# A change to a kernel

A Trainium2 kernel in Tile for eight cores. Each change is traced through the code before it is run; then its result is given, and at the end why.

## The inputs

From the reference program:

~~~python
kernel_name = 'mk_prb_d1_jaxref_r4_5f4b47'
~~~

The reference program's inputs, by name, type and shape, before any split over the cores:

~~~text
L0_attn_x: bfloat16 [4, 512, 512]
L0_attn_W_in: bfloat16 [512, 512]
L0_attn_W_out: bfloat16 [512, 512]
L0_attn_decay: bfloat16 [512]
L0_attn_bias: bfloat16 [512]
L0_ffn_wg_router: bfloat16 [32, 512]
L0_ffn_w_gate: bfloat16 [32, 512, 352]
L0_ffn_w_up: bfloat16 [32, 512, 352]
L0_ffn_w_down: bfloat16 [32, 352, 512]
L0_ffn_ws_gate: bfloat16 [512, 704]
L0_ffn_ws_up: bfloat16 [512, 704]
L0_ffn_ws_down: bfloat16 [704, 512]
~~~

## The kernel

This version passes the check below.

~~~python
import numpy as np
import ml_dtypes
import concourse.bass as bass
import concourse.tile as tile
from concourse import mybir
BF = mybir.dt.bfloat16
F32 = mybir.dt.float32
ALU = mybir.AluOpType
ACT = mybir.ActivationFunctionType
AX = mybir.AxisListType
D = 512
F = 352
E = 32
NEL = 4
FS = 704
W0 = 48
W1 = 64
OFF1 = 16
CAP = 80
BLK = 64
NM = 68
BIG = 3.0e38
FCH = [(0, 128), (128, 128), (256, 96)]
def input_shard_spec():
    return {"L0_attn_x": (("core_a", "core_b"), "hbm", None)}
def _tables():
    i = np.arange(128)
    ident = np.eye(128)
    upper = (i[:, None] <= i[None, :]).astype(np.float64)
    ones = np.ones((128, 128))
    consts = np.concatenate([ident, upper, ones], axis=1).astype(ml_dtypes.bfloat16)
    coef = np.zeros((8, 128, NM, 8), np.float32)
    for r in range(8):
        coef[r, :, :32, :r] = 1.0
        coef[r, :, 32:64, (r + 4) % 8] = 1.0
        if r % 2 == 1:
            coef[r, :, 64:, r - 1] = 1.0
    return consts, coef.reshape(8, 128, NM * 8)
def kernel(tc: tile.TileContext, ins: dict, outs: list) -> None:
    nc = tc.nc
    out = outs[0]
    consts_np, coef_np = _tables()
    consts_d = nc.inline_tensor(consts_np, name="consts_tab")
    coef_d = nc.inline_tensor(coef_np, name="coef_tab")
    ET = mybir.EngineType
    with (
        tc.tile_pool(name="sb", bufs=1) as sb,
        tc.tile_pool(name="work", bufs=3) as work,
        tc.tile_pool(name="acc", bufs=1, space=bass.MemoryType.PSUM) as accp,
        tc.tile_pool(name="ps", bufs=6, space=bass.MemoryType.PSUM) as psp,
        tc.manual_schedule(engines={ET.PE, ET.Activation, ET.DVE, ET.Pool, ET.SP}),
    ):
        def psum(shape, dt=F32):
            return psp.tile(shape, dt, name="pst", tag="pst")
        xs = [sb.tile([128, 8, 2, 4, CAP], BF, name=f"xs{k}", tag=f"xs{k}") for k in range(2)]
        xr = [sb.tile([128, 8, 2, 4, CAP], BF, name=f"xr{k}") for k in range(2)]
        meta = sb.tile([128, NM], F32, name="meta")
        metas = sb.tile([128, 8, NM], F32, name="metas")
        yr = [sb.tile([128, 5, D], BF, name=f"yr{k}") for k in range(NEL)]
        fin = [sb.tile([128, D], BF, name=f"fin{j}") for j in range(2)]
        allf = [sb.tile([128, 8, D], BF, name=f"allf{j}") for j in range(2)]
        with tc.collective(
            replica_groups=[list(range(8))],
            shared_outs=[t[:] for t in (*xr, metas, *yr, *allf)],
            sems=11,
        ) as cc:
            S_X, S_M, S_Y, S_F = cc.sems[0:2], cc.sems[2], cc.sems[3:9], cc.sems[9:11]
            x_sb = sb.tile([128, 2, D], BF, name="x_sb")
            con = sb.tile([128, 384], BF, name="con")
            wgr = sb.tile([32, D], BF, name="wgr")
            dec4 = sb.tile([4, 128], BF, name="dec4")
            bias = sb.tile([128, D], BF, name="bias")
            win = work.tile([128, 4, D], BF, name="win", tag="wio", bufs=1)
            wsg = sb.tile([128, 4, FS], BF, name="wsg", tag="wsg")
            wsu = sb.tile([128, 4, FS], BF, name="wsu", tag="wsu")
            coef = sb.tile([128, NM, 8], F32, name="coef")
            wsd = sb.tile([128, 6, D], BF, name="wsd")
            wout = work.tile([128, 4, D], BF, name="wout", tag="wio", bufs=1)
            wg = [sb.tile([128, 4, F], BF, name=f"wg{k}") for k in range(NEL - 1)]
            wu = [sb.tile([128, 4, F], BF, name=f"wu{k}") for k in range(NEL - 1)]
            wd = [sb.tile([128, 3, D], BF, name=f"wd{k}") for k in range(NEL - 1)]
            wgu3 = sb.tile([128, 2, 4, F], BF, name="wgu3", tag="wsg")
            wg.append(wgu3[:, 0])
            wu.append(wgu3[:, 1])
            wd.append(sb.tile([128, 3, D], BF, name="wd3", tag="wsu"))
            xv = ins["L0_attn_x"][0].rearrange("(j p) d -> p j d", p=128)
            nc.sync.dma_start(out=x_sb[:, 0], in_=xv[:, 0])
            nc.scalar.dma_start(out=con[:, 0:128], in_=consts_d[:, 0:128])
            nc.scalar.dma_start(out=wgr[:], in_=ins["L0_ffn_wg_router"][:, :])
            nc.sync.dma_start(out=x_sb[:, 1], in_=xv[:, 1])
            nc.scalar.dma_start(out=con[:, 128:384], in_=consts_d[:, 128:384])
            nc.sync.dma_start(out=win[:], in_=ins["L0_attn_W_in"][:, :].rearrange("(c p) d -> p c d", p=128))
            nc.sync.dma_start(out=dec4[:], in_=ins["L0_attn_decay"][:].rearrange("(c p) -> c p", p=128))
            nc.sync.dma_start(out=bias[:], in_=ins["L0_attn_bias"][:].rearrange("(o d) -> o d", o=1).to_broadcast([128, D]))
            nc.sync.dma_start(out=wsg[:], in_=ins["L0_ffn_ws_gate"][:, :].rearrange("(c p) f -> p c f", p=128))
            nc.sync.dma_start(out=wsu[:], in_=ins["L0_ffn_ws_up"][:, :].rearrange("(c p) f -> p c f", p=128))
            pid = nc.sync.partition_id()
            nc.sync.dma_start(
                out=coef[:],
                in_=coef_d[bass.ds(pid, 1), :, :].rearrange("o p (f r) -> p (o f) r", r=8),
            )
            def load_expert(k):
                nc.sync.dma_start(
                    out=wg[k][:],
                    in_=ins["L0_ffn_w_gate"][bass.ds(pid * NEL + k, 1), :, :].rearrange("o (c p) f -> p (o c) f", p=128),
                )
                nc.sync.dma_start(
                    out=wu[k][:],
                    in_=ins["L0_ffn_w_up"][bass.ds(pid * NEL + k, 1), :, :].rearrange("o (c p) f -> p (o c) f", p=128),
                )
                nc.sync.dma_start(
                    out=wd[k][:, 0:2, :],
                    in_=ins["L0_ffn_w_down"][bass.ds(pid * NEL + k, 1), 0:256, :].rearrange("o (c p) d -> p (o c) d", p=128),
                )
                nc.sync.dma_start(
                    out=wd[k][0:96, 2:3, :],
                    in_=ins["L0_ffn_w_down"][bass.ds(pid * NEL + k, 1), 256:352, :].rearrange("o p d -> p o d"),
                )
            nc.sync.dma_start(out=wsd[:, 0:5, :], in_=ins["L0_ffn_ws_down"][0:640, :].rearrange("(c p) d -> p c d", p=128))
            nc.sync.dma_start(out=wsd[0:64, 5, :], in_=ins["L0_ffn_ws_down"][640:704, :])
            nc.sync.dma_start(out=wout[:], in_=ins["L0_attn_W_out"][:, :].rearrange("(c p) d -> p c d", p=128))
            for k in range(NEL):
                load_expert(k)
            ident = con[:, 0:128]
            upper = con[:, 128:256]
            ones = con[:, 256:384]
            acc = [accp.tile([128, D], F32, name=f"acc{j}") for j in range(2)]
            wz = sb.tile([128, D], BF, name="wz")
            nc.vector.memset(wz[:], 0.0)
            def spin(n):
                for _ in range(n):
                    nc.tensor.matmul(acc[0][:, 0:256], lhsT=wz[:, 0:128], rhs=wz[:, 0:256], start=True, stop=True)
            spin(9)
            mhalf = sb.tile([128, 2], F32, name="mhalf")
            nc.gpsimd.memset(mhalf[:], -0.5)
            lx = sb.tile([128, 2, 34], F32, name="lx")
            nc.gpsimd.memset(lx[:, :, 32:34], BIG)
            io = [sb.tile([128, w, 16], BF, name=f"io{j}") for j, w in ((0, W0), (1, W1))]
            nc.gpsimd.iota(io[0][:], [[1, W0], [0, 16]], base=1, channel_multiplier=0, allow_small_or_imprecise_dtypes=True)
            warm = sb.tile([128, 2], F32, name="warm")
            nc.scalar.activation(out=warm[:], in_=mhalf[:], func=ACT.Tanh)
            st = sb.tile([128, 2, 6], F32, name="st")
            mv = sb.tile([128, 2, 2], F32, name="mv")
            for j in range(2):
                nc.vector.bn_stats(out=st[:, j, :], in_=x_sb[:, j, :])
            for j in range(2):
                nc.vector.bn_aggr(out=mv[:, j, :], in_=st[:, j, :])
            ve = sb.tile([128, 2], F32, name="ve")
            nc.vector.tensor_scalar(out=ve[:], in0=mv[:, :, 1], scalar1=1e-5, scalar2=None, op0=ALU.add)
            negm = sb.tile([128, 2], F32, name="negm")
            nc.vector.tensor_scalar(out=negm[:], in0=mv[:, :, 0], scalar1=-1.0, scalar2=None, op0=ALU.mult)
            rstd = sb.tile([128, 2], F32, name="rstd")
            nc.gpsimd.tensor_tensor(out=rstd[:], in0=ve[:], in1=mhalf[:], op=ALU.pow)
            nc.gpsimd.iota(io[1][:, 0:W0], [[1, W0], [0, 16]], base=OFF1 + 1, channel_multiplier=0, allow_small_or_imprecise_dtypes=True)
            nc.gpsimd.iota(io[1][:, W0:W1], [[-1, W1 - W0], [0, 16]], base=CAP, channel_multiplier=0, allow_small_or_imprecise_dtypes=True)
            xT_ps = [psum([128, 4, 128], BF) for j in range(2)]
            for c in range(4):
                nc.tensor.transpose(xT_ps[0][:, c, :], x_sb[:, 0, c * 128:(c + 1) * 128], ident)
            wr_ps = psum([128, 4, 32], BF)
            for c in range(4):
                nc.tensor.transpose(wr_ps[:, c, :], wgr[:, c * 128:(c + 1) * 128], con[0:32, 0:32])
            for c in range(4):
                nc.tensor.transpose(xT_ps[1][:, c, :], x_sb[:, 1, c * 128:(c + 1) * 128], ident)
            spin(3)
            xT = sb.tile([128, 2, 4, 128], BF, name="xT", tag="xT")
            wrT = sb.tile([128, 4, 32], BF, name="wrT")
            nc.scalar.copy(out=xT[:, 0], in_=xT_ps[0][:])
            nc.scalar.copy(out=wrT[:], in_=wr_ps[:])
            nc.vector.tensor_copy(out=xT[:, 1], in_=xT_ps[1][:])
            lg_ps = psum([128, 3, 32])
            for c in range(4):
                nc.tensor.matmul(lg_ps[:, 2, :], lhsT=ones, rhs=wrT[:, c, :], start=c == 0, stop=c == 3)
            for j in range(2):
                for c in range(4):
                    nc.tensor.matmul(lg_ps[:, j, :], lhsT=xT[:, j, c, :], rhs=wrT[:, c, :], start=c == 0, stop=c == 3)
            spin(5)
            cs = sb.tile([128, 32], F32, name="cs")
            nc.scalar.copy(out=cs[:], in_=lg_ps[:, 2, :])
            mx = sb.tile([128, 2, 8], F32, name="mx")
            rep = sb.tile([128, 2, 34], F32, name="rep")
            mask = sb.tile([128, 2, 32], BF, name="mask")
            for j in range(2):
                nc.vector.scalar_tensor_tensor(
                    out=lx[:, j, 0:32], in0=cs[:], scalar=negm[:, j:j + 1], in1=lg_ps[:, j, :], op0=ALU.mult, op1=ALU.add
                )
            for j in range(2):
                nc.vector.max(out=mx[:, j, :], in_=lx[:, j, :])
            for j in range(2):
                nc.vector.match_replace(out=rep[:, j, :], in_to_replace=mx[:, j, :], in_values=lx[:, j, :], imm_value=-BIG)
            for j in range(2):
                nc.vector.tensor_scalar(
                    out=mask[:, j, :].rearrange("p (q r k) -> p q r k", q=2, r=8),
                    in0=rep[:, j, 0:32].rearrange("p (r q k) -> p q r k", q=2, r=8),
                    scalar1=-BIG, scalar2=None, op0=ALU.is_equal,
                )
            xn = sb.tile([128, 2, D], BF, name="xn")
            for j in range(2):
                nc.vector.tensor_scalar(
                    out=xn[:, j, :], in0=x_sb[:, j, :], scalar1=mv[:, j, 0:1], scalar2=rstd[:, j:j + 1],
                    op0=ALU.subtract, op1=ALU.mult,
                )
            winT = sb.tile([128, 4, D], BF, name="winT", tag="wT")
            def turn_win(c):
                tp = psum([128, 4, 128], BF)
                for e in range(4):
                    nc.tensor.transpose(tp[:, e, :], win[:, e, c * 128:(c + 1) * 128], ident)
                nc.scalar.copy(out=winT[:, c, :], in_=tp[:].rearrange("p e q -> p (e q)"))
            turn_win(0)
            turn_win(1)
            pc_ps = psum([128, 2, 2, 32])
            nc.tensor.matmul(pc_ps[:, 0], lhsT=upper, rhs=mask[:], start=True, stop=True)
            nc.tensor.matmul(pc_ps[:, 1], lhsT=ones, rhs=mask[:], start=True, stop=True)
            turn_win(2)
            turn_win(3)
            xnT = sb.tile([128, 4, 256], BF, name="xnT")
            xnT_pss = []
            for j in range(2):
                xnT_ps = psum([128, 4, 128], BF)
                for c in range(4):
                    nc.tensor.transpose(xnT_ps[:, c, :], xn[:, j, c * 128:(c + 1) * 128], ident)
                xnT_pss.append(xnT_ps)
            nc.scalar.copy(out=xnT[:, :, 0:128], in_=xnT_pss[0][:])
            dec_ps = psum([128, 4], BF)
            nc.tensor.transpose(dec_ps[:], dec4[:], con[0:4, 0:4])
            pc = sb.tile([128, 2, 2, 32], F32, name="pc")
            nc.vector.tensor_copy(out=pc[:], in_=pc_ps[:])
            incl, cnt = pc[:, 0], pc[:, 1]
            v = sb.tile([128, 2, 32], BF, name="v")
            so1 = sb.tile([128, 32], F32, name="so1")
            nc.vector.scalar_tensor_tensor(out=so1[:], in0=cnt[:, 0, :], scalar=float(OFF1), in1=incl[:, 1, :], op0=ALU.max, op1=ALU.add)
            nc.vector.tensor_tensor(out=v[:, 0, :], in0=incl[:, 0, :], in1=mask[:, 0, :], op=ALU.mult)
            nc.vector.tensor_tensor(out=v[:, 1, :], in0=so1[:], in1=mask[:, 1, :], op=ALU.mult)
            nc.vector.tensor_copy(out=xnT[:, :, 128:256], in_=xnT_pss[1][:])
            P = [[sb.tile([128, w, 16], BF, name=f"P{j}{pr}") for j, w in ((0, W0), (1, W1))] for pr in range(2)]
            for pr in range(2):
                for j, w in ((0, W0), (1, W1)):
                    nc.vector.tensor_tensor(
                        out=P[pr][j][:], in0=io[j][:],
                        in1=v[:, j, pr * 16:pr * 16 + 16].unsqueeze(1).to_broadcast([128, w, 16]),
                        op=ALU.is_equal,
                    )
            pj = sb.tile([128, 4, 256], F32, name="pj")
            for e in range(4):
                pp = psum([128, 256])
                for c in range(4):
                    nc.tensor.matmul(pp[:], lhsT=winT[:, c, e * 128:(e + 1) * 128], rhs=xnT[:, c, :], start=c == 0, stop=c == 3)
                nc.scalar.copy(out=pj[:, e, :], in_=pp[:])
            th = sb.tile([128, 4], F32, name="th")
            nc.scalar.activation(out=th[:], in_=dec_ps[:], func=ACT.Tanh, scale=0.5)
            dk = sb.tile([128, 4], F32, name="dk")
            nc.gpsimd.tensor_scalar(out=dk[:], in0=th[:], scalar1=0.5, scalar2=0.5, op0=ALU.mult, op1=ALU.add)
            omd = sb.tile([128, 4], F32, name="omd")
            nc.gpsimd.tensor_scalar(out=omd[:], in0=th[:], scalar1=-0.5, scalar2=0.5, op0=ALU.mult, op1=ALU.add)
            slow = sb.tile([128, 2, D], F32, name="slow")
            for j in range(2):
                nc.gpsimd.tensor_tensor(out=slow[:, j, :], in0=x_sb[:, j, :], in1=bias[:], op=ALU.add)
            for e in range(4):
                sloc = work.tile([128, 256], F32, name="sloc", bufs=2)
                nc.vector.tensor_tensor_scan(
                    out=sloc[:], data0=dk[:, e:e + 1].to_broadcast([128, 256]), data1=pj[:, e, :],
                    initial=0.0, op0=ALU.mult, op1=ALU.add,
                )
                nc.vector.tensor_copy(out=meta[:, 64 + e:65 + e], in_=sloc[:, 255:256])
            nc.vector.tensor_tensor(out=meta[:, 0:32], in0=cnt[:, 0, :], in1=cnt[:, 1, :], op=ALU.add)
            nc.vector.scalar_tensor_tensor(out=meta[:, 32:64], in0=cnt[:, 0, :], scalar=float(OFF1), in1=cnt[:, 1, :], op0=ALU.max, op1=ALU.add)
            cc.remote_dma_broadcast_einops(metas[:], meta[:], remote_sem=S_M, repeat="R p f -> S p R f")
            cc.wait_inc(S_M, 16, acquire=[metas[:]])
            def gather(pr, engines):
                n = 0
                for ke in range(2):
                    po = psum([128, 4, 8, 16])
                    for c in range(4):
                        a0 = xn[:, 0, c * 128:(c + 1) * 128]
                        a1 = xn[:, 1, c * 128:(c + 1) * 128]
                        p0, p1 = (P[pr][j][:].rearrange("p s (r k) -> p r k s", r=8)[:, :, ke] for j in range(2))
                        pm = psum([128, 8, BLK])
                        nc.tensor.matmul(pm[:, :, 0:16], lhsT=a0, rhs=p0[:, :, 0:16], start=True, stop=True)
                        nc.tensor.matmul(pm[:, :, 16:48], lhsT=a0, rhs=p0[:, :, 16:48], start=True, stop=False)
                        nc.tensor.matmul(pm[:, :, 16:48], lhsT=a1, rhs=p1[:, :, 0:32], start=False, stop=True)
                        nc.tensor.matmul(pm[:, :, 48:64], lhsT=a1, rhs=p1[:, :, 32:48], start=True, stop=True)
                        nc.tensor.matmul(po[:, c], lhsT=a1, rhs=p1[:, :, 48:64], start=True, stop=True)
                        (nc.scalar.copy if engines[n % len(engines)] == "a" else nc.vector.tensor_copy)(out=xs[pr][:, :, ke, c, 0:BLK], in_=pm[:])
                        n += 1
                    (nc.scalar.copy if engines[n % len(engines)] == "a" else nc.vector.tensor_copy)(
                        out=xs[pr][:, :, ke, :, BLK:CAP].rearrange("p r c s -> p c r s"), in_=po[:])
                    n += 1
                cc.remote_dma_broadcast_einops(
                    xr[pr][:].rearrange("p r k c s -> p r (k c s)"),
                    xs[pr][:].rearrange("p r k c s -> p r (k c s)"),
                    remote_sem=S_X[pr], rearrange="R p S f -> S p R f",
                )
                cc.wait_inc(S_X[pr], 16, acquire=[xr[pr][:]])
            gather(0, "ad")
            gather(1, "ad")
            nb = sb.tile([128, 2], F32, name="nb")
            nc.vector.scalar_tensor_tensor(out=nb[:], in0=mx[:, :, 2], scalar=-1.0, in1=rstd[:], op0=ALU.mult, op1=ALU.mult)
            ex = sb.tile([128, 2, 32], F32, name="ex")
            zs = sb.tile([128, 2], F32, name="zs")
            for j in range(2):
                nc.scalar.activation(
                    out=ex[:, j, :].rearrange("p (q r k) -> p q r k", q=2, r=8),
                    in_=lx[:, j, 0:32].rearrange("p (r q k) -> p q r k", q=2, r=8),
                    func=ACT.Exp, bias=nb[:, j:j + 1], scale=rstd[:, j:j + 1], accum_out=zs[:, j:j + 1],
                )
            em = sb.tile([128, 2, 32], F32, name="em")
            nc.gpsimd.tensor_tensor(out=em[:], in0=ex[:], in1=mask[:], op=ALU.mult)
            hs = sb.tile([128, 6, 256], BF, name="hs")
            def shared_up(f):
                fw = 128 if f < 5 else 64
                gp = psum([128, 2, 256])
                for u, w in ((0, wsg), (1, wsu)):
                    for c in range(4):
                        nc.tensor.matmul(gp[0:fw, u, :], lhsT=w[:, c, f * 128:f * 128 + fw], rhs=xnT[:, c, :], start=c == 0, stop=c == 3)
                sg = work.tile([128, 256], BF, name="sgs")
                nc.scalar.activation(out=sg[0:fw, :], in_=gp[0:fw, 0, :], func=ACT.Silu)
                nc.vector.tensor_tensor(out=hs[0:fw, f, :], in0=sg[0:fw, :], in1=gp[0:fw, 1, :], op=ALU.mult)
            for f in range(6):
                shared_up(f)
            def combine_weights():
                ss = sb.tile([128, 2], F32, name="ss")
                nc.vector.tensor_reduce(out=ss[:], in_=em[:], axis=AX.X, op=ALU.add)
                den = sb.tile([128, 2], F32, name="den")
                nc.vector.scalar_tensor_tensor(out=den[:], in0=zs[:], scalar=1e-20, in1=ss[:], op0=ALU.mult, op1=ALU.add)
                rden = sb.tile([128, 2], F32, name="rden")
                nc.vector.reciprocal(out=rden[:], in_=den[:])
                mc = sb.tile([128, NM, 8], F32, name="mc")
                nc.vector.tensor_tensor(out=mc[:], in0=metas[:].rearrange("p r f -> p f r"), in1=coef[:], op=ALU.mult)
                pre = sb.tile([128, NM], F32, name="pre")
                nc.vector.tensor_reduce(out=pre[:], in_=mc[:], axis=AX.X, op=ALU.add)
                gpos = sb.tile([128, 2, 32], F32, name="gpos")
                nc.vector.tensor_tensor(out=gpos[:], in0=incl, in1=pre[:, 0:32].unsqueeze(1).to_broadcast([128, 2, 32]), op=ALU.add)
                nc.vector.tensor_tensor(out=gpos[:, 1, :], in0=gpos[:, 1, :], in1=cnt[:, 0, :], op=ALU.add)
                wv = sb.tile([128, 2, 32], F32, name="wv")
                for j in range(2):
                    nc.vector.tensor_scalar(out=wv[:, j, :], in0=em[:, j, :], scalar1=rden[:, j:j + 1], scalar2=None, op0=ALU.mult)
                wvb = sb.tile([128, 2, 32], BF, name="wvb")
                nc.vector.scalar_tensor_tensor(out=wvb[:], in0=gpos[:], scalar=768.5, in1=wv[:], op0=ALU.is_lt, op1=ALU.mult)
                return pre, wvb
            PT = [sb.tile([128, 7, 128], BF, name=f"PT{k}") for k in range(NEL)]
            Pw = [work.tile([128, 7, 8, 16], BF, name=f"Pw{k}", bufs=1) for k in range(NEL)]
            def weigh(k):
                pr, ke = k // 2, k % 2
                for j, n, g in ((0, 3, 0), (1, 4, 3)):
                    wvk = wvb[:, j, pr * 16:pr * 16 + 16].rearrange("p (r k) -> p k r", r=8)[:, ke]
                    nc.gpsimd.tensor_tensor(
                        out=Pw[k][:, g:g + n], in0=P[pr][j][:].rearrange("p (i s) (r k) -> p k i r s", r=8, i=n)[:, ke],
                        in1=wvk.unsqueeze(1).unsqueeze(3).to_broadcast([128, n, 8, 16]), op=ALU.mult,
                    )
            def turn(k):
                tp = psum([128, 7, 128], BF)
                for g in range(7):
                    nc.tensor.transpose(tp[:, g, :], Pw[k][:, g].rearrange("p r s -> p (r s)"), ident)
                nc.scalar.copy(out=PT[k][:, 0:3], in_=tp[:, 0:3])
                nc.vector.tensor_copy(out=PT[k][:, 3:7], in_=tp[:, 3:7])
            woutT = sb.tile([128, 4, D], BF, name="woutT", tag="wT")
            for c in range(4):
                tp = psum([128, 4, 128], BF)
                for e in range(4):
                    nc.tensor.transpose(tp[:, e, :], wout[:, e, c * 128:(c + 1) * 128], ident)
                nc.scalar.mul(out=woutT[:, c, :], in_=tp[:].rearrange("p e q -> p (e q)"), mul=omd[:, c:c + 1])
            for j in range(2):
                tj = slice(j * 128, (j + 1) * 128)
                for f in range(6):
                    fw = 128 if f < 5 else 64
                    nc.tensor.matmul(acc[j][:], lhsT=hs[0:fw, f, tj], rhs=wsd[0:fw, f, :], start=f == 0, stop=False)
            def merge(pr):
                x5 = xr[pr][:].rearrange("p r k c s -> p r (k c) s")
                for a, b in ((0, 4), (4, 0)):
                    nc.vector.tensor_tensor(
                        out=x5[:, a:a + 4, :, 48:64], in0=x5[:, a:a + 4, :, 48:64], in1=x5[:, b:b + 4, :, 64:80], op=ALU.add
                    )
            def attention_out():
                states = sb.tile([128, 4, 256], BF, name="states", tag="xT")
                for e in range(4):
                    nc.vector.tensor_tensor_scan(
                        out=states[:, e, :], data0=dk[:, e:e + 1].to_broadcast([128, 256]), data1=pj[:, e, :],
                        initial=pre[:, 64 + e:65 + e], op0=ALU.mult, op1=ALU.add,
                    )
                for j in range(2):
                    for e in range(4):
                        nc.tensor.matmul(acc[j][:], lhsT=states[:, e, j * 128:(j + 1) * 128], rhs=woutT[:, e, :], start=False, stop=False)
            ye2 = [sb.tile([128, 2, 5, D], BF, name=f"ye{k}", tag=f"xs{k}") for k in range(2)]
            ye = [ye2[k // 2][:, k % 2] for k in range(NEL)]
            hT = [work.tile([128, 3, 4, 8, 16], BF, name="hT", tag="hT", bufs=3) for k in range(NEL)]
            def gate_up(k, i0, i1):
                pr, ke = k // 2, k % 2
                ni = i1 - i0
                ss_ = slice(i0 * 16, i1 * 16)
                for f, (f0, fw) in enumerate(FCH):
                    gp = psum([128, 8, ni * 16])
                    up = psum([128, 8, ni * 16])
                    for dst, w in ((gp, wg[k]), (up, wu[k])):
                        for c in range(4):
                            nc.tensor.matmul(dst[0:fw], lhsT=w[:, c, f0:f0 + fw], rhs=xr[pr][:, :, ke, c, ss_], start=c == 0, stop=c == 3)
                    sg = work.tile([128, 8, ni * 16], BF, name="sg")
                    nc.scalar.activation(out=sg[0:fw], in_=gp[0:fw], func=ACT.Silu)
                    nc.vector.tensor_tensor(
                        out=hT[k][0:fw, f, i0:i1].rearrange("p i b s -> p b i s"),
                        in0=sg[0:fw].rearrange("p b (i s) -> p b i s", i=ni),
                        in1=up[0:fw].rearrange("p b (i s) -> p b i s", i=ni), op=ALU.mult,
                    )
            def down(k, groups):
                for n, i in enumerate(groups):
                    yp = psum([128, D])
                    for f, (f0, fw) in enumerate(FCH):
                        nc.tensor.matmul(yp[:], lhsT=hT[k][0:fw, f, i].rearrange("p b s -> p (b s)"), rhs=wd[k][0:fw, f, :], start=f == 0, stop=f == 2)
                    (nc.scalar.copy if n % 2 else nc.vector.tensor_copy)(out=ye[k][:, i, :], in_=yp[:])
                    if i == 3:
                        nc.scalar.copy(out=ye[k][0:64, 4, :], in_=yp[64:128, :])
                        nc.vector.tensor_copy(out=ye[k][64:128, 4, :], in_=yp[0:64, :])
            def give_back(k, i0, i1, sem):
                cc.remote_dma_broadcast_einops(
                    yr[k][:, i0:i1, :].rearrange("p i d -> p (i d)"), ye[k][:, i0:i1, :].rearrange("p i d -> p (i d)"),
                    remote_sem=sem, rearrange="R (S p) f -> S (R p) f",
                )
                cc.wait_inc(sem, 16, acquire=[yr[k][:, i0:i1, :]])
            def combine(k, j, groups, stop=False):
                for i in groups:
                    nc.tensor.matmul(
                        acc[j][:], lhsT=PT[k][:, (i if j == 0 else i + 2), :], rhs=yr[k][:, i, :],
                        start=False, stop=stop and i == groups[-1],
                    )
            ov = out[:, :, :].rearrange("b (h j p) d -> p j (b h) d", h=2, p=128)
            def finish(j):
                nc.vector.tensor_tensor(out=fin[j][:], in0=acc[j][:], in1=slow[:, j, :], op=ALU.add)
                cc.remote_dma_broadcast_einops(allf[j][:], fin[j][:], remote_sem=S_F[j], repeat="R p f -> S p R f")
                cc.wait_inc(S_F[j], 16, acquire=[allf[j][:]])
            def store(j):
                for q in range(4):
                    (nc.sync if q % 2 else nc.scalar).dma_start(out=ov[:, j, 2 * q:2 * q + 2], in_=allf[j][:, 2 * q:2 * q + 2, :])
            merge(0)
            pre, wvb = combine_weights()
            for k in range(NEL):
                weigh(k)
            gate_up(0, 0, 4)
            attention_out()
            turn(0)
            turn(1)
            down(0, (3, 0, 1, 2))
            give_back(0, 0, 5, S_Y[0])
            merge(1)
            gate_up(1, 0, 4)
            combine(0, 0, (0, 1, 2))
            combine(0, 1, (1, 2, 3, 4))
            down(1, (3, 0, 1, 2))
            give_back(1, 0, 5, S_Y[1])
            gate_up(2, 0, 3)
            turn(2)
            turn(3)
            combine(1, 0, (0, 1, 2))
            down(2, (0, 1, 2))
            give_back(2, 0, 3, S_Y[2])
            gate_up(3, 0, 3)
            combine(1, 1, (1, 2, 3, 4))
            down(3, (0, 1, 2))
            give_back(3, 0, 3, S_Y[3])
            gate_up(2, 3, 4)
            combine(2, 0, (0, 1, 2))
            down(2, (3,))
            give_back(2, 3, 5, S_Y[4])
            gate_up(3, 3, 4)
            combine(2, 1, (1, 2))
            down(3, (3,))
            give_back(3, 3, 5, S_Y[5])
            combine(3, 0, (0, 1, 2), stop=True)
            finish(0)
            combine(3, 1, (1, 2))
            combine(2, 1, (3, 4))
            combine(3, 1, (3, 4), stop=True)
            finish(1)
        store(0)
        store(1)
~~~

## The check

Each version is built for the chip and then run in the instruction-level simulator with its race detector on. The run must end, and the outputs must be finite and agree with the reference within bounds. A version can fail by a data race, a semaphore race, a deadlock, NaN or inf, wrong values, a read of memory that it has not written, or a refusal by the build. The simulator fills memory that was never written with NaN and refuses most reads of bytes that still belong to an earlier tile. Tile gives a tile its slot at its first write; tiles of one tag take their slots in the order in which the code first writes them, while other ready work may be reordered; a deadlock over slots is found when the kernel is built.

## Change 1, to the kernel above

~~~diff
--- before.py
+++ after.py
@@ -3,6 +3,7 @@
 import concourse.bass as bass
 import concourse.tile as tile
 from concourse import mybir
+from concourse.libnrt import PhysicalAddress, get_dma_mask_from_physical, logical_to_physical_core_id
 BF = mybir.dt.bfloat16
 F32 = mybir.dt.float32
 ALU = mybir.AluOpType
@@ -117,7 +118,7 @@
                     in_=ins["L0_ffn_w_down"][bass.ds(pid * NEL + k, 1), 256:352, :].rearrange("o p d -> p o d"),
                 )
             nc.sync.dma_start(out=wsd[:, 0:5, :], in_=ins["L0_ffn_ws_down"][0:640, :].rearrange("(c p) d -> p c d", p=128))
-            nc.sync.dma_start(out=wsd[0:64, 5, :], in_=ins["L0_ffn_ws_down"][640:704, :])
+            nc.sync.dma_start(out=wsd[64:128, 5, :], in_=ins["L0_ffn_ws_down"][640:704, :])
             nc.sync.dma_start(out=wout[:], in_=ins["L0_attn_W_out"][:, :].rearrange("(c p) d -> p c d", p=128))
             for k in range(NEL):
                 load_expert(k)
@@ -131,6 +132,7 @@
                 for _ in range(n):
                     nc.tensor.matmul(acc[0][:, 0:256], lhsT=wz[:, 0:128], rhs=wz[:, 0:256], start=True, stop=True)
             spin(9)
+            nc.gpsimd.memset(wsd[0:64, 5, :], 0.0)
             mhalf = sb.tile([128, 2], F32, name="mhalf")
             nc.gpsimd.memset(mhalf[:], -0.5)
             lx = sb.tile([128, 2, 34], F32, name="lx")
@@ -306,14 +308,14 @@
             nc.gpsimd.tensor_tensor(out=em[:], in0=ex[:], in1=mask[:], op=ALU.mult)
             hs = sb.tile([128, 6, 256], BF, name="hs")
             def shared_up(f):
-                fw = 128 if f < 5 else 64
+                f0 = min(f * 128, FS - 128)
                 gp = psum([128, 2, 256])
                 for u, w in ((0, wsg), (1, wsu)):
                     for c in range(4):
-                        nc.tensor.matmul(gp[0:fw, u, :], lhsT=w[:, c, f * 128:f * 128 + fw], rhs=xnT[:, c, :], start=c == 0, stop=c == 3)
+                        nc.tensor.matmul(gp[:, u, :], lhsT=w[:, c, f0:f0 + 128], rhs=xnT[:, c, :], start=c == 0, stop=c == 3)
                 sg = work.tile([128, 256], BF, name="sgs")
-                nc.scalar.activation(out=sg[0:fw, :], in_=gp[0:fw, 0, :], func=ACT.Silu)
-                nc.vector.tensor_tensor(out=hs[0:fw, f, :], in0=sg[0:fw, :], in1=gp[0:fw, 1, :], op=ALU.mult)
+                nc.scalar.activation(out=sg[:], in_=gp[:, 0, :], func=ACT.Silu)
+                nc.vector.tensor_tensor(out=hs[:, f, :], in0=sg[:], in1=gp[:, 1, :], op=ALU.mult)
             for f in range(6):
                 shared_up(f)
             def combine_weights():
@@ -361,8 +363,7 @@
             for j in range(2):
                 tj = slice(j * 128, (j + 1) * 128)
                 for f in range(6):
-                    fw = 128 if f < 5 else 64
-                    nc.tensor.matmul(acc[j][:], lhsT=hs[0:fw, f, tj], rhs=wsd[0:fw, f, :], start=f == 0, stop=False)
+                    nc.tensor.matmul(acc[j][:], lhsT=hs[:, f, tj], rhs=wsd[:, f, :], start=f == 0, stop=False)
             def merge(pr):
                 x5 = xr[pr][:].rearrange("p r k c s -> p r (k c) s")
                 for a, b in ((0, 4), (4, 0)):
@@ -370,12 +371,6 @@
                         out=x5[:, a:a + 4, :, 48:64], in0=x5[:, a:a + 4, :, 48:64], in1=x5[:, b:b + 4, :, 64:80], op=ALU.add
                     )
             def attention_out():
-                states = sb.tile([128, 4, 256], BF, name="states", tag="xT")
-                for e in range(4):
-                    nc.vector.tensor_tensor_scan(
-                        out=states[:, e, :], data0=dk[:, e:e + 1].to_broadcast([128, 256]), data1=pj[:, e, :],
-                        initial=pre[:, 64 + e:65 + e], op0=ALU.mult, op1=ALU.add,
-                    )
                 for j in range(2):
                     for e in range(4):
                         nc.tensor.matmul(acc[j][:], lhsT=states[:, e, j * 128:(j + 1) * 128], rhs=woutT[:, e, :], start=False, stop=False)
@@ -401,13 +396,20 @@
                     )
             def down(k, groups):
                 for n, i in enumerate(groups):
+                    if i == 3:
+                        for h, copy in ((0, nc.scalar.copy), (1, nc.vector.tensor_copy)):
+                            hd = slice(h * 256, h * 256 + 256)
+                            yp = psum([128, 256])
+                            for f, (f0, fw) in enumerate(FCH):
+                                nc.tensor.matmul(yp[:], lhsT=hT[k][0:fw, f, i].rearrange("p b s -> p (b s)"), rhs=wd[k][0:fw, f, hd], start=f == 0, stop=f == 2)
+                            copy(out=ye[k][:, 3, hd], in_=yp[:])
+                            copy(out=ye[k][0:64, 4, hd], in_=yp[64:128, :])
+                            copy(out=ye[k][64:128, 4, hd], in_=yp[0:64, :])
+                        continue
                     yp = psum([128, D])
                     for f, (f0, fw) in enumerate(FCH):
                         nc.tensor.matmul(yp[:], lhsT=hT[k][0:fw, f, i].rearrange("p b s -> p (b s)"), rhs=wd[k][0:fw, f, :], start=f == 0, stop=f == 2)
                     (nc.scalar.copy if n % 2 else nc.vector.tensor_copy)(out=ye[k][:, i, :], in_=yp[:])
-                    if i == 3:
-                        nc.scalar.copy(out=ye[k][0:64, 4, :], in_=yp[64:128, :])
-                        nc.vector.tensor_copy(out=ye[k][64:128, 4, :], in_=yp[0:64, :])
             def give_back(k, i0, i1, sem):
                 cc.remote_dma_broadcast_einops(
                     yr[k][:, i0:i1, :].rearrange("p i d -> p (i d)"), ye[k][:, i0:i1, :].rearrange("p i d -> p (i d)"),
@@ -423,8 +425,18 @@
             ov = out[:, :, :].rearrange("b (h j p) d -> p j (b h) d", h=2, p=128)
             def finish(j):
                 nc.vector.tensor_tensor(out=fin[j][:], in0=acc[j][:], in1=slow[:, j, :], op=ALU.add)
-                cc.remote_dma_broadcast_einops(allf[j][:], fin[j][:], remote_sem=S_F[j], repeat="R p f -> S p R f")
-                cc.wait_inc(S_F[j], 16, acquire=[allf[j][:]])
+                for arm in tc.SwitchCoreId([ET.Pool]):
+                    me = arm.logical % 8
+                    chip = [
+                        logical_to_physical_core_id(arm.logical - me + r, arm.node_id_4, trn_type="TRN2") for r in range(8)
+                    ]
+                    masks = [get_dma_mask_from_physical(c, chip[0]) for c in chip]
+                    to = PhysicalAddress.from_phys(chip[0])
+                    cc.remote_dma(
+                        allf[j][:, me, :], fin[j][:], remote_sem=S_F[j], pid=to.pnc, routing_id=to.rid, dma_engine_mask=masks[me]
+                    )
+                    if me == 0:
+                        cc.wait_inc(S_F[j], sum(bin(m).count("1") for m in masks), acquire=[allf[j][:]])
             def store(j):
                 for q in range(4):
                     (nc.sync if q % 2 else nc.scalar).dma_start(out=ov[:, j, 2 * q:2 * q + 2], in_=allf[j][:, 2 * q:2 * q + 2, :])
@@ -432,6 +444,12 @@
             pre, wvb = combine_weights()
             for k in range(NEL):
                 weigh(k)
+            states = sb.tile([128, 4, 256], BF, name="states", tag="xT")
+            for e in range(4):
+                nc.vector.tensor_tensor_scan(
+                    out=states[:, e, :], data0=dk[:, e:e + 1].to_broadcast([128, 256]), data1=pj[:, e, :],
+                    initial=pre[:, 64 + e:65 + e], op0=ALU.mult, op1=ALU.add,
+                )
             gate_up(0, 0, 4)
             attention_out()
             turn(0)
@@ -455,15 +473,15 @@
             down(3, (0, 1, 2))
             give_back(3, 0, 3, S_Y[3])
             gate_up(2, 3, 4)
-            combine(2, 0, (0, 1, 2))
+            gate_up(3, 3, 4)
             down(2, (3,))
             give_back(2, 3, 5, S_Y[4])
-            gate_up(3, 3, 4)
-            combine(2, 1, (1, 2))
             down(3, (3,))
             give_back(3, 3, 5, S_Y[5])
+            combine(2, 0, (0, 1, 2))
             combine(3, 0, (0, 1, 2), stop=True)
             finish(0)
+            combine(2, 1, (1, 2))
             combine(3, 1, (1, 2))
             combine(2, 1, (3, 4))
             combine(3, 1, (3, 4), stop=True)
~~~

### Trace

1. The hunks, in order.
 - An import of three physical-address helpers.
 - `wsd` chunk 5 moves from partitions 0:64 to 64:128, and a Pool memset zeroes `wsd[0:64, 5, :]`.
 - `shared_up` uses `f0 = min(f * 128, FS - 128)` and always 128 rows. The shared down matmuls read all 128 rows of `hs` and `wsd`.
 - `states` (tag `xT`) and its four scans move ahead of `gate_up(0, 0, 4)`.
 - `down` splits group 3 into two 256-column `pst` tiles, each copied by one engine into groups 3 and 4 of `ye`.
 - `finish` replaces the broadcast on `S_F[j]` with per-core arms sending to `chip[0]`; only `me == 0` waits.
 - The tail moves `gate_up(3, 3, 4)` earlier and `combine(2, ...)` later.

2. Shared expert indices. For f=0, f0=0; f=3, f0=384; f=4, f0=512 (to 640); f=5, f0=min(640, 576)=576, columns 576:704, inside FS=704. In chunk 5, row p of `hs` is hidden unit 576+p. Rows 64:128 are units 640:704, and `wsd[64:128, 5]` holds `ws_down[640:704]`, so they pair. Rows 0:64 repeat units 576:640, already counted in f=4. Are they counted twice? `nc.gpsimd.memset(wsd[0:64, 5, :], 0.0)` makes their product zero, and `hs` is finite there because all 128 rows of `gp` are written by matmuls. The sum is unchanged.

3. Who writes every byte of `wsd` that the full-height matmul reads? Chunks 0:5 come from the first DMA, rows 64:128 of chunk 5 from the second, rows 0:64 of chunk 5 from the memset. The three ranges are disjoint, and Tile orders the reader behind all of them. The memset is a legal GpSimd write to SBUF. It sits early on Pool and waits on no later work.

4. PSUM in `shared_up`: `gp` is [128, 2, 256] fp32, 2048 bytes, one bank. The u=1 group starts after the u=0 group has finished, so clearing written bits does no harm to the completed u=0 sums. The bank use is sound.

5. Move of `states`. Names: `pre` is bound by `pre, wvb = combine_weights()` above the scans, and `attention_out` reads `states` from the enclosing scope after its assignment. Slot: tag `xT` has one buffer; the old tile's last readers are the `lg_ps` matmuls, far earlier on PE. `dk` comes from Pool work queued before both gathers, `pj` from ScalarE copies. Could DVE block on something that needs a later DVE instruction? The scans need only `pre`, which is on DVE before them, and `dk`, `pj`. No cycle.

6. Group 3 of `down`, first trip `down(0, (3, 0, 1, 2))`. At n=0, h=0 takes a `pst` slot, runs f=0,1,2 with start at 0 and stop at 2, and ScalarE makes three copies; h=1 does the same with DVE. Columns 0:256 and 256:512 cover D=512. Group 4 receives rows 64:128 into 0:64 and 0:64 into 64:128, the same swap as before. Do two engines meet in one bank? Each half is its own tile, padded to a bank, and is read by one engine only; `accp` has 2 banks and `psp` 6, eight in all. Then `continue` leaves n=1,2,3 with their old parity. The last call, `down(3, (3,))`, behaves alike. `ye` output bytes for groups 3 and 4 are complete before `give_back(k, 3, 5, ...)`.

7. Tail order. hT has 3 slots for 4 tiles: `hT[3]` is first written in `gate_up(3, 0, 3)` and takes the slot of `hT[0]`, released after `down(0, ...)`, already queued. Moving `gate_up(3, 3, 4)` ahead of `down(2, (3,))` writes a tile already allocated, so no slot cycle arises. acc[0] receives groups 0,1,2 for k=0,1,2,3 and stop comes with k=3. acc[1] receives (1,2,3,4) for k=0 and k=1, then k=2 (1,2), k=3 (1,2), k=2 (3,4), k=3 (3,4) with stop. Each is counted once. The waits on S_Y[2] to S_Y[5] remain in issue order, and every core gives back before any of the moved combines.

8. `finish` on core 0. Each arm r sends `fin[j]` to slot `allf[j][:, r, :]`, eight disjoint 512-column slots. If `get_dma_mask_from_physical` gives the engines used per sender, the count `sum(bin(m).count("1") for m in masks)` totals the senders' increments, the self-send included. The Trainium skill says each participating engine posts a +1 after its data, which agrees with counting engines; it does not describe these helpers. S_F[0] and S_F[1] are separate, so an early core's second send cannot satisfy the first wait. `acquire=[allf[j][:]]` guards the store on core 0.

9. `finish` on cores 1 to 7. Does anything wait there for increments that never arrive? `if me == 0:` emits the wait only in the first arm, so no hang arises. Does anyone write `allf` there? No printed line does: all sends go to `chip[0]`. Yet `store(j)` lies outside the switch, so these cores copy unwritten `allf` to their own `out`. No engine computes on it. The result matters only if those copies of the output are compared, or if a DMA of unwritten bytes is refused. Which core's replicated output is judged is not printed.

10. Weighing. The weight layout, scan move, PSUM split and tail order close on their own lines. The riskiest new access is `in_=allf[j][:, 2 * q:2 * q + 2, :]` on cores 1 to 7, which carries the simulator's NaN. On core 0 it is closed by the `wait_inc` with its acquire. The gather to one core is consistent with a replicated output taken from core 0, where all values are complete. The forecast is a narrow pass, with NaN in the other cores' outputs as the main way to fail.

Verdict before the run: it passes the check (chance of passing: 56 in 100).

### Result

The version read memory that it had not written, or went out of bounds.

~~~text
concourse.bass_interp.WorkerFailure: Worker process crashed during simulation: 2 (exit code 1), 3 (exit code 1), 4 (exit code 1), 5 (exit code 1), 7 (exit code 1)
Worker 2 raised RuntimeError: Attempt to read data for sbuf tensor allf0_120 (id: 18) accessed memory that's uninitialized
(The other workers' errors are in this exception's `raised`, and on stderr.)
~~~

## Trying a fix

Step 9 found it: worker 2's `allf_120` (id 18) is an `allf` tile that `store(j)` reads on a core receiving none of the sends to `chip[0]`. Workers 3, 4, 5 and 7 crashed too, their errors not shown. The repair confines both stores to core 0.

~~~diff
--- before.py
+++ after.py
@@ -439,6 +439,8 @@
                         cc.wait_inc(S_F[j], sum(bin(m).count("1") for m in masks), acquire=[allf[j][:]])
             def store(j):
-                for q in range(4):
-                    (nc.sync if q % 2 else nc.scalar).dma_start(out=ov[:, j, 2 * q:2 * q + 2], in_=allf[j][:, 2 * q:2 * q + 2, :])
+                for arm in tc.SwitchCoreId([ET.SP, ET.Activation]):
+                    if arm.logical % 8 == 0:
+                        for q in range(4):
+                            (nc.sync if q % 2 else nc.scalar).dma_start(out=ov[:, j, 2 * q:2 * q + 2], in_=allf[j][:, 2 * q:2 * q + 2, :])
             merge(0)
             pre, wvb = combine_weights()
~~~

Cores 1 to 7 no longer read `allf`; core 0 reads it after the counted arrivals, since the join carries its count to the later switch. Both calls of `store` are covered. Two risks remain: a switch over SP and Activation with empty arms is new to this code, and `out` stays unwritten on seven cores, which fails if those copies are compared. A pass is somewhat likelier than not. Chance of passing: 57 in 100.

The patched version passed the check.

The patch cures the fault: seven cores no longer issue the DMA that reads `allf`, and core 0 stores after its counted arrivals. The run also accepts a switch over SP and Activation with empty arms, and shows that the check does not need the other cores' `out`; the patched version was not run on a chip. The message names `allf0_120`, not the `allf_120` quoted above; that tile is `allf[0]`, which `store(0)` reads. The seven other copies of the output are never written now; change 1 had already stopped sending them the result. Storing the result elsewhere would need sends to the cores that store it.

## Why change 1 failed

Deciding rule, from the check's text: a version can fail by a read of memory that it has not written, and here the source of the store's DMA is such a read. Before the change the broadcast on `S_F[j]` filled all eight slots of `allf[j]` on every core, and its `wait_inc` with `acquire=[allf[j][:]]` held each core's store until they had arrived.

After it no wait rescues cores 1 to 7. `wait_inc` only declares a count, and the join pads the arms that lack it, so their DMAs go ahead.

On a chip (not run) those cores would presumably copy whatever those bytes hold; core 0's result does not read them, so likely only the checker objects.

The trace in hindsight. Step 9 reached the fault and dropped it: "The result matters only if those copies of the output are compared, or if a DMA of unwritten bytes is refused." The second condition was printed: a version fails by "a read of memory that it has not written". The DMA source itself is that read, on every schedule, whichever core's output is judged. Step 10 then rested the pass on core 0 alone and named NaN as the main risk, where a refused read comes first. The patched version passed with seven outputs unwritten, so comparison of those copies was not what decided.

Step 7 speaks of S_Y waits that "remain in issue order", and step 9 asks whether cores 1 to 7 wait for increments that never arrive and answers from the missing call in their arms; its "no hang" is right, but because the join pads those arms up to the largest count announced. `wait_inc` as used here executes nothing; it makes later accesses of the acquired buffer wait. Step 8 is right about core 0: eight disjoint slots and separate semaphores.

To carry over. When a broadcast into a buffer becomes a gather to one core, check on each other core that every later read of that buffer, a DMA store included, still has a writer. An output that nobody compares does not excuse the read under this check.
